# A change to a kernel

A Trainium2 kernel in Tile for eight cores. Each change is traced through the code before it is run; then its result is given, and at the end why.

## The inputs

From the reference program:

~~~python
kernel_name = 'mk_pixart_resid_d1_seqx_r4_2f8f26'
~~~

The reference program's inputs, by name, type and shape, before any split over the cores:

~~~text
x: bfloat16 [2, 1024, 256]
ctx_1024: bfloat16 [2, 154, 256]
condB_tau: bfloat16 [2]
fside_BxS2_0: bfloat16 [2, 154]
L0_xcond_Wq: bfloat16 [256, 256]
L0_xcond_bq: bfloat16 [256]
L0_xcond_Wk: bfloat16 [256, 256]
L0_xcond_bk: bfloat16 [256]
L0_xcond_Wv: bfloat16 [256, 256]
L0_xcond_bv: bfloat16 [256]
L0_xcond_Wo: bfloat16 [256, 256]
L0_xcond_bo: bfloat16 [256]
L0_ffn_router_w: bfloat16 [256, 8]
L0_ffn_router_b: bfloat16 [8]
L0_ffn_w1: bfloat16 [8, 256, 2048]
L0_ffn_b1: bfloat16 [8, 2048]
L0_ffn_w2: bfloat16 [8, 1024, 256]
L0_ffn_b2: bfloat16 [8, 256]
~~~

## The kernel

This version passes the check below.

~~~python
from contextlib import ExitStack
import numpy as np
from concourse import mybir
import concourse.bass as bass
from concourse.replica_groups import get_cc_xor_peer_info
BF = mybir.dt.bfloat16
F32 = mybir.dt.float32
I32 = mybir.dt.int32
U32 = mybir.dt.uint32
F16 = mybir.dt.float16
ALU = mybir.AluOpType
ACTF = mybir.ActivationFunctionType
AX = mybir.AxisListType
S = 154
SP = 160
CAP = 112
NH = 4 * CAP
W = 2 * NH
NWARM = 7
NFILL = 28
NKEEP = 2
NWAIT = 1
NTAIL = 3
POOL = [mybir.EngineType.Pool]
def input_shard_spec():
    return {"x": (None, ("core_a", "core_b", "hbm"), None)}
def kernel(tc, ins, outs):
    nc = tc.nc
    out = outs[0]
    x = ins["x"]
    V, A, T, G = nc.vector, nc.scalar, nc.tensor, nc.gpsimd
    with tc.sbuf_pool(name="cst", bufs=1) as cp, tc.sbuf_pool(name="wts", bufs=1) as wp, \
            tc.sbuf_pool(name="wk", bufs=2) as kp, \
            tc.psum_pool(name="ps", bufs=2) as pp:
        def tile_c(shape, dt, name):
            return cp.tile(shape, dt, name=name)
        class Chain:
            def __init__(self):
                self.prev = None
            def __call__(self, *a, **k):
                i = T.matmul(*a, skip_group_check=True, **k)
                if self.prev is not None:
                    tc.add_manual_dep(i.ins, self.prev.ins.name,
                                      mybir.DependencyInfo(mybir.DependencyClass.NoSync,
                                                           mybir.DependencyReason.DATA), reason="bank order")
                self.prev = i
                return i
        def after(i, j):
            tc.add_manual_dep(i.ins, j.ins.name,
                              mybir.DependencyInfo(mybir.DependencyClass.NoSync, mybir.DependencyReason.DATA),
                              reason="engine order")
        A.preload_act_table_set("natural_log_exp_and_others")
        ones = tile_c([128, 128], BF, "ones")
        V.memset(ones[:], 1.0)
        ident = tile_c([128, 128], BF, "ident")
        G.memset(ident[:], 1.0)
        G.affine_select(out=ident[:], in_=ident[:], compare_op=ALU.is_equal, fill=0.0, base=0,
                        pattern=[[-1, 128]], channel_multiplier=1)
        warm = pp.tile([128, 512], F32, name="warm", tag="sc3", bufs=1)
        for i in range(NWARM):
            T.matmul(warm[:], ones[:], ones[:].unsqueeze(1).to_broadcast([128, 4, 128]), start=True, stop=True)
        x_sb = tile_c([128, 2, 256], BF, "x_sb")
        ctx_sb = tile_c([128, 2, 256], BF, "ctx_sb")
        ctxr_sb = tile_c([26, 2, 256], BF, "ctxr_sb")
        wnat = {nm: tile_c([128, 2, 256], BF, "n" + nm) for nm in ("Wk", "Wq", "Wv", "Wo")}
        def wload(q, nm):
            q.dma_start(out=wnat[nm][:], in_=ins["L0_xcond_" + nm][:].rearrange("(j p) d -> p j d", p=128))
        taucol = tile_c([128, 2], BF, "taucol")
        drow2 = tile_c([128, 2, S], BF, "drow2")
        V.memset(drow2[:].rearrange("p b s -> p (b s)").bitcast(I32), 0x3F803F80)
        rw_sb = tile_c([128, 2, 8], BF, "rw_sb")
        nc.sync.dma_start(out=x_sb[:], in_=x[:].rearrange("b p d -> p b d"))
        nc.sync.dma_start(out=ctx_sb[:], in_=ins["ctx_1024"][:, 0:128, :].rearrange("b p d -> p b d"))
        wload(nc.sync, "Wk")
        nc.sync.dma_start(out=ctxr_sb[:], in_=ins["ctx_1024"][:, 128:154, :].rearrange("b p d -> p b d"))
        nc.sync.dma_start(out=taucol[:], in_=ins["condB_tau"][:].rearrange("(o b) -> o b", o=1).to_broadcast([128, 2]))
        wload(nc.sync, "Wq")
        wload(nc.sync, "Wv")
        wload(nc.sync, "Wo")
        nc.sync.dma_start(out=rw_sb[:], in_=ins["L0_ffn_router_w"][:].rearrange("(k p) e -> p k e", p=128))
        pidx = np.arange(128)
        cf = np.zeros((2, 128, 32), np.float32)
        cf[:, :, 0] = 0.25 * (pidx % 32 < 16)
        cf[:, :, 1] = 0.25 * (pidx % 32 == 16) + 1.0 * (pidx % 32 == 17)
        for h in range(4):
            cf[:, :, 2 + h] = (pidx // 32 == h)
            cf[:, :, 6 + h] = (pidx // 32 == h) * (pidx % 32 < 26)
        for h in range(2):
            cf[h, :, 10:18] = (np.arange(8)[None, :] + 4 * h) % 8
            cf[h, :, 18] = 4 * h
        cf[:, :, 19:27] = np.arange(8)[None, None, :]
        cst = tile_c([128, 32], F32, "cst")
        hmask = cst[:, 2:6]
        hones = cst[:, 6:10]
        brow = tile_c([128, 4, 256], BF, "brow")
        rbrow = tile_c([1, 8], BF, "rbrow")
        b1n = tile_c([128, 128], BF, "b1n")
        b2_sb = tile_c([8, 256], BF, "b2_sb")
        V.memset(brow[:, 3, :].bitcast(F32), 0.0)
        def rowload(i, nm):
            nc.gpsimd.dma_start(out=brow[0:1, i, :], in_=ins["L0_xcond_" + nm][:].rearrange("(o d) -> o d", o=1))
        nc.gpsimd.dma_start(out=drow2[0:1], in_=ins["fside_BxS2_0"][:].rearrange("(o b) s -> o b s", o=1))
        rowload(0, "bq")
        gplace = G.partition_id() % 2
        place = nc.sync.partition_id() % 2
        nc.gpsimd.dma_start(out=cst[:], in_=nc.inline_tensor(cf, name="cst_table")[
            bass.ds(gplace, 1)].rearrange("o p c -> (o p) c"))
        rowload(2, "bv")
        rowload(3, "bo")
        nc.gpsimd.dma_start(out=rbrow[:], in_=ins["L0_ffn_router_b"][:].rearrange("(o e) -> o e", o=1))
        V.memset(b1n[:].bitcast(F32), 0.0)
        nc.gpsimd.dma_start(out=b1n[0:64], in_=ins["L0_ffn_b1"][bass.ds(gplace * 4, 4)].rearrange("e (m c) -> (e m) c", c=128))
        nc.gpsimd.dma_start(out=b2_sb[0:4], in_=ins["L0_ffn_b2"][bass.ds(gplace * 4, 4)])
        nc.gpsimd.dma_start(out=b2_sb[4:8], in_=ins["L0_ffn_b2"][bass.ds(4 - gplace * 4, 4)])
        w1t = [wp.tile([128, 2, 2048], BF, name=f"w1_{e}") for e in range(8)]
        w2t = [wp.tile([128, 8, 256], BF, name=f"w2_{e}") for e in range(8)]
        def load_expert(q, t, src):
            w1v = ins["L0_ffn_w1"][src].rearrange("o (k p) (g f) -> p (o k) g f", p=128, g=2)
            t1v = w1t[t][:].rearrange("p k (g f) -> p k g f", g=2)
            w2v = ins["L0_ffn_w2"][src].rearrange("o (k p) f -> p (o k) f", p=128)
            loads = [q.dma_start(out=t1v[:, :, g, c * 512:(c + 1) * 512], in_=w1v[:, :, g, c * 512:(c + 1) * 512])
                     for c in range(2) for g in (1, 0)]
            return loads + [q.dma_start(out=w2t[t][:], in_=w2v)]
        for j in range(3):
            load_expert(nc.sync, j, bass.ds(place * 4 + j, 1))
        TWk = tile_c([128, 2, 16, 32], BF, "TWk")
        TWq = tile_c([128, 2, 16, 32], BF, "TWq")
        ctxR4 = tile_c([128, 2, 2, 4, 32], BF, "ctxR4")
        Kr = tile_c([128, 2, 4, 4, 32], BF, "Kr")
        qrow = tile_c([128, 16, 32], BF, "qrow")
        krow = tile_c([128, 16, 32], BF, "krow")
        trow = tile_c([128, 2, 128], BF, "trow")
        e0 = tile_c([128, 128], BF, "e0")
        epsc = tile_c([128, 1], F32, "epsc")
        Vp = tile_c([128, 2, 16, 17], BF, "Vp")
        x1 = tile_c([128, 2, 256], F32, "x1")
        def zero(t, *dims):
            V.memset(t[:].rearrange(*dims).bitcast(F32), 0.0)
        V.memset(epsc[:], 1e-5)
        zero(TWk, "p k h e -> p (k h e)")
        zero(TWq, "p k h e -> p (k h e)")
        st1 = tile_c([128, 2, 6], F32, "st1")
        mv1 = tile_c([128, 2, 2], F32, "mv1")
        rs1 = tile_c([128, 2], F32, "rs1")
        for b in range(2):
            V.bn_stats(st1[:, b], x_sb[:, b])
            V.bn_aggr(mv1[:, b], st1[:, b])
        A.activation(rs1[:], mv1[:, :, 1], ACTF.Ln, bias=epsc[:])
        A.activation(rs1[:], rs1[:], ACTF.Exp, scale=-0.5)
        V.scalar_tensor_tensor(rs1[:], rs1[:], 0.25, taucol[:], op0=ALU.mult, op1=ALU.mult)
        zero(krow, "p h e -> p (h e)")
        V.memset(krow[0:2, :, 17:18], -1.0)
        V.memset(krow[0:1, :, 17:18], 0.0)
        V.memset(krow[0:1, :, 16:17], 1.0)
        zero(qrow, "p h e -> p (h e)")
        V.memset(qrow[0:2, :, 16:17], 1.0)
        V.memset(qrow[0:1, :, 16:17], 0.0)
        V.memset(trow[:].rearrange("p b n -> p (b n)").bitcast(I32), 0x3E803E80)
        V.tensor_scalar(trow[0:1], taucol[0:1].unsqueeze(2).to_broadcast([1, 2, 128]), 0.25, None, op0=ALU.mult)
        A.activation(Kr[:].rearrange("p b t h s -> p (b t) (h s)"), ones[:].unsqueeze(1).to_broadcast([128, 8, 128]),
                     ACTF.Copy, scale=0.0)
        A.activation(ctxR4[:].rearrange("p k b h s -> p (k b) (h s)"),
                     ones[:].unsqueeze(1).to_broadcast([128, 4, 128]), ACTF.Copy, scale=0.0)
        zero(e0, "p n -> p n")
        V.memset(e0[0:1], 1.0)
        V.memset(Vp[:, :, :, 16:17], 1.0)
        tri = tile_c([128, 128], BF, "tri")
        G.memset(tri[:], 1.0)
        G.affine_select(out=tri[:], in_=tri[:], compare_op=ALU.is_gt, fill=0.0, base=0,
                        pattern=[[1, 128]], channel_multiplier=-1)
        iota = tile_c([128, 1024], F16, "iota")
        G.iota(iota[:], pattern=[[1, 1024]], base=0, channel_multiplier=0,
               allow_small_or_imprecise_dtypes=True)
        def pe_T(dst_ps, src, k_rows=128):
            return T.transpose(dst_ps, src, ident[0:k_rows, 0:k_rows])
        def wtrans(nm):
            ps = pp.tile([128, 2, 256], BF, name="psT", tag="tp")
            for k in range(2):
                for j in range(2):
                    pe_T(ps[:, k, j * 128:(j + 1) * 128], wnat[nm][:, j, k * 128:(k + 1) * 128])
            return ps
        ctxT = tile_c([128, 2, 2, S], BF, "ctxT")
        ps = pp.tile([128, 2, 2, 256], BF, name="psT", tag="tp")
        for b in range(2):
            for k in range(2):
                pe_T(ps[:, k, b, 0:128], ctx_sb[:, b, k * 128:(k + 1) * 128])
        for b in range(2):
            for k in range(2):
                pe_T(ps[:, k, b, 128:154], ctxr_sb[:, b, k * 128:(k + 1) * 128], 26)
        A.copy(ctxT[:].rearrange("p k b s -> p (k b) s"), ps[:, :, :, 0:S].rearrange("p k b s -> p (k b) s"))
        for k in range(2):
            G.tensor_copy(ctxR4[:, k, :, :, 0:26],
                          ctxT[:, k, :, 128:154].unsqueeze(2).to_broadcast([128, 2, 4, 26]))
        ps = wtrans("Wk")
        V.tensor_copy(TWk[:, :, :, 0:16], ps[:].rearrange("p k (h e) -> p k h e", e=16))
        xn = tile_c([128, 2, 256], BF, "xn")
        xnT = tile_c([128, 2, 256], BF, "xnT")
        for b in range(2):
            V.tensor_scalar(xn[:, b], x_sb[:, b], mv1[:, b, 0:1], rs1[:, b:b + 1], op0=ALU.subtract, op1=ALU.mult)
        V.tensor_copy(qrow[0:1, :, 0:16], brow[0:1, 0, :].rearrange("o (h e) -> o h e", e=16))
        ps = wtrans("Wq")
        A.copy(TWq[:, :, :, 0:16], ps[:].rearrange("p k (h e) -> p k h e", e=16))
        ps = pp.tile([128, 2, 256], BF, name="psT", tag="tp")
        for b in range(2):
            for k in range(2):
                pe_T(ps[:, k, b * 128:(b + 1) * 128], xn[:, b, k * 128:(k + 1) * 128])
        V.tensor_copy(xnT[:], ps[:])
        Kp = tile_c([128, 4, 2, S], BF, "Kp")
        Qa = tile_c([128, 4, 256], BF, "Qa")
        for t in range(4):
            ps = pp.tile([128, 2, S], F32, name="psK", tag=f"sc{t}", bufs=1)
            ch = Chain()
            for k in range(2):
                ch(ps[:], TWk[:, k].rearrange("p h e -> p (h e)")[:, t * 128:(t + 1) * 128],
                   ctxT[:, k], start=(k == 0), stop=False)
            ch(ps[:], krow[:].rearrange("p h e -> p (h e)")[:, t * 128:(t + 1) * 128], drow2[:],
               start=False, stop=True)
            A.copy(Kp[:, t], ps[:])
            G.tensor_tensor(Kr[:, :, t, :, 0:26],
                            Kp[:, t, :, 128:154].unsqueeze(2).to_broadcast([128, 2, 4, 26]),
                            hmask.unsqueeze(1).unsqueeze(3).to_broadcast([128, 2, 4, 26]), op=ALU.mult)
        for t in range(4):
            qps = pp.tile([128, 256], F32, name="psQ", tag="mm")
            ch = Chain()
            for k in range(2):
                ch(qps[:], TWq[:, k].rearrange("p h e -> p (h e)")[:, t * 128:(t + 1) * 128],
                   xnT[:, k, :], start=(k == 0), stop=False)
            ch(qps[:], qrow[:].rearrange("p h e -> p (h e)")[:, t * 128:(t + 1) * 128],
               trow[:].rearrange("p b n -> p (b n)"), start=False, stop=True)
            if t % 2 == 0:
                V.tensor_copy(Qa[:, t], qps[:])
            else:
                A.copy(Qa[:, t], qps[:])
        def score_mms(b, Q):
            psr = pp.tile([128, 4, 128], F32, name="psr", tag="mm")
            psm = [pp.tile([128, 4, 128], F32, name="psm", tag=f"sc{h}", bufs=1) for h in range(4)]
            for t in range(4):
                for h in range(4):
                    T.matmul(psm[h][:, t, :], Kp[h * 32:(h + 1) * 32, t, b, 0:128],
                             Q[h * 32:(h + 1) * 32, t, :],
                             start=True, stop=True, tile_position=(h * 32, 0))
            for t in range(4):
                T.matmul(psr[:, t, :], Kr[:, b, t].rearrange("p h s -> p (h s)"), Q[:, t, :],
                         start=True, stop=True)
            pm = kp.tile([128, 4, 4, 128], BF, name="pm")
            pr = kp.tile([128, 4, 128], BF, name="pr")
            for h in range(4):
                A.activation(pm[:, h], psm[h][:], ACTF.Exp)
            A.activation(pr[:], psr[:], ACTF.Exp)
            return pm, pr
        ps_b = [score_mms(0, Qa[:, :, 0:128])]
        Vr = tile_c([128, 2, 4, 4, 17], BF, "Vr")
        WvT = tile_c([128, 2, 256], BF, "WvT")
        WoT = tile_c([128, 2, 272], BF, "WoT")
        ps = wtrans("Wv")
        V.tensor_copy(WvT[:], ps[:])
        G.tensor_copy(Vr[:, :, :, :, 16].rearrange("p b t h -> p (b t) h"),
                      hones.unsqueeze(1).to_broadcast([128, 8, 4]))
        for b in range(2):
            ps = pp.tile([128, 512], F32, name="psV", tag="tp")
            ch = Chain()
            for k in range(2):
                ch(ps[:, 0:256], ctxT[:, k, b, 0:128], WvT[:, k], start=(k == 0), stop=(k == 1))
            for k in range(2):
                ch(ps[:, 256:512], ctxR4[:, k, b].rearrange("p h s -> p (h s)"), WvT[:, k],
                   start=(k == 0), stop=(k == 1))
            V.tensor_copy(Vp[:, b, :, 0:16], ps[:, 0:256].rearrange("p (h e) -> p h e", e=16))
            V.tensor_tensor(Vr[:, b, :, :, 0:16],
                            ps[:, 256:512].rearrange("p (t h e) -> p t h e", h=4, e=16),
                            hones.unsqueeze(1).unsqueeze(3).to_broadcast([128, 4, 4, 16]), op=ALU.mult)
        ps = wtrans("Wo")
        V.tensor_copy(WoT[:, :, 0:256], ps[:])
        ps = pp.tile([128, 2, 8], F32, name="psrw", tag="tp")
        ch = Chain()
        for k in range(2):
            ch(ps[:, 0], ones[:, 0:128], rw_sb[:, k], start=(k == 0), stop=(k == 1))
        ch(ps[:, 1], ones[0:1, 0:128], rbrow[:], start=False, stop=True)
        rwb = tile_c([128, 2, 8], F32, "rwb")
        V.tensor_copy(rwb[:], ps[:])
        rwf = tile_c([128, 2, 8], F32, "rwf")
        rwc = tile_c([128, 2, 2, 8], BF, "rwc")
        for k in range(2):
            V.scalar_tensor_tensor(rwf[:, k], rwb[:, 0], -1.0 / 256, rw_sb[:, k], op0=ALU.mult, op1=ALU.add)
        V.tensor_copy(rwc[:, 0], rwf[:])
        V.tensor_tensor(rwc[:, 1], rwf[:], rwc[:, 0], op=ALU.subtract)
        ps = pp.tile([128, 2, 8], F32, name="pswr", tag="tp")
        ch = Chain()
        for m in range(2):
            for j in range(2):
                for i in range(2):
                    ch(ps[:, m], wnat["Wo"][:, j, m * 128:(m + 1) * 128], rwc[:, i, j],
                       start=(m == 0 and j == 0 and i == 0), stop=(j == 1 and i == 1))
        wrf = tile_c([128, 2, 8], F32, "wrf")
        V.tensor_copy(wrf[:], ps[:])
        V.tensor_copy(WoT[:, :, 256:264], wrf[:])
        V.tensor_tensor(WoT[:, :, 264:272], wrf[:], WoT[:, :, 256:264], op=ALU.subtract)
        ps = pp.tile([128, 4], F32, name="psb", tag="tp")
        ch = Chain()
        for i in range(2):
            for k in range(2):
                ch(ps[:, 2 * i + k:2 * i + k + 1], brow[0:1, 2 + i, k * 128:(k + 1) * 128], ones[0:1, 0:1],
                   start=(i == 0 and k == 0), stop=True)
        bcol = tile_c([128, 4], BF, "bcol")
        V.tensor_copy(bcol[:], ps[:])
        bcb = tile_c([128, 4, 128], BF, "bcb")
        G.tensor_copy(bcb[:], bcol[:].unsqueeze(2).to_broadcast([128, 4, 128]))
        xT = tile_c([128, 2, 256], BF, "xT")
        ps = pp.tile([128, 2, 256], BF, name="psT", tag="tp")
        for b in range(2):
            for k in range(2):
                pe_T(ps[:, k, b * 128:(b + 1) * 128], x_sb[:, b, k * 128:(k + 1) * 128])
        V.tensor_copy(xT[:], ps[:])
        ps_b.append(score_mms(1, Qa[:, :, 128:256]))
        OT = tile_c([128, 2, 256], BF, "OT")
        xn2b = tile_c([128, 2, 256], BF, "xn2b")
        ixf = tile_c([128, 2], F32, "ixf")
        Mh = tile_c([128, 2, 8], BF, "Mh")
        ix8 = tile_c([128, 2, 8], U32, "ix8")
        pos0 = tile_c([128, 2], F32, "pos0")
        iot8 = tile_c([128, 8], U32, "iot8")
        capo = tile_c([1, 2, 8], BF, "capo")
        V.tensor_copy(iot8[:], cst[:, 10:18])
        V.tensor_scalar(capo[:], cst[0:1, 19:27].unsqueeze(1).to_broadcast([1, 2, 8]), float(CAP), None, op0=ALU.mult)
        rs = tile_c([128, 2, 16], F32, "rsum")
        rk = tile_c([128, 2], F32, "rk")
        rk2 = tile_c([128, 2], F32, "rk2")
        Sel0 = tile_c([128, 2, 2 * NH], BF, "Sel0")
        Xs = tile_c([128, W], BF, "Xs")
        XX = tile_c([128, 2, W], BF, "XX")
        ysz = tile_c([128, 4, 2, 256], BF, "ysz")
        yr = tile_c([128, 4, 256], BF, "yr")
        every = tile_c([128, 2, 8, 256], BF, "every")
        zcol = tile_c([128, 1], BF, "zcol")
        G.memset(zcol[:], 0.0)
        cnti = tile_c([128, 4], F32, "cnti")
        sgs = [tile_c([128, 4, CAP], BF, f"sgs{i}") for i in range(2)]
        yTs = [tile_c([128, 4, CAP], BF, f"yTs{i}") for i in range(2)]
        for t in sgs + yTs:
            G.memset(t[:].rearrange("p q n -> p (q n)").bitcast(F32), 0.0)
        SelT = tile_c([128, 8, 2, 128], BF, "SelT")
        MhT = tile_c([8, 2, 128], BF, "MhT")
        ysl = tile_c([128, 8, 256], BF, "ysl")
        fin = tile_c([128, 2, 256], BF, "fin")
        def attend(b, pm, pr):
            po = pp.tile([128, 16, 17], F32, name="po", tag="mm")
            ch = Chain()
            for h in range(4):
                for t in range(4):
                    ch(po[:, 4 * t + h, :], pm[:, h, t, :], Vp[:, b, 4 * t + h, :],
                       start=(t == 0 and h == 0), stop=False)
            for t in range(4):
                ch(po[:, 4 * t:4 * t + 4, :].rearrange("p h e -> p (h e)"), pr[:, t, :],
                   Vr[:, b, t].rearrange("p h e -> p (h e)"), start=False, stop=(t == 3))
            V.reciprocal(rs[:, b], po[:, :, 16])
            on = kp.tile([128, 16, 16], BF, name="on")
            V.tensor_tensor(on[:], po[:, :, 0:16], rs[:, b].unsqueeze(2).to_broadcast([128, 16, 16]), op=ALU.mult)
            pt = pp.tile([128, 2, 128], BF, name="pt", tag="tp")
            for k in range(2):
                pe_T(pt[:, k], on[:].rearrange("p h e -> p (h e)")[:, k * 128:(k + 1) * 128])
            V.tensor_copy(OT[:, :, b * 128:(b + 1) * 128], pt[:])
            px = pp.tile([128, 264], F32, name="px", tag=f"sc{b}", bufs=1)
            ch = Chain()
            lgc = px[:, 256:264]
            ch(px[:, 0:256], ident[:], x_sb[:, b], start=True, stop=False)
            ch(px[:, 0:256], e0[:], brow[:, 3, :], start=False, stop=False)
            for k in range(2):
                ch(px[:], bcb[:, k], WoT[:, k, 0:264], start=False, stop=False)
                ch(lgc, bcb[:, k], WoT[:, k, 264:272], start=False, stop=False)
                for i in range(2):
                    ch(lgc, xT[:, k, b * 128:(b + 1) * 128], rwc[:, i, k], start=False, stop=False)
                    ch(lgc, bcb[:, 2 + k], rwc[:, i, k], start=False, stop=False)
            for k in range(2):
                ch(px[:], OT[:, k, b * 128:(b + 1) * 128], WoT[:, k, 0:264], start=False, stop=False)
            for k in range(2):
                ch(lgc, OT[:, k, b * 128:(b + 1) * 128], WoT[:, k, 264:272], start=False, stop=(k == 1))
            st = kp.tile([128, 6], F32, name="st2")
            mv = kp.tile([128, 2], F32, name="mv2")
            rs2 = kp.tile([128, 1], F32, name="rs2")
            nmr = kp.tile([128, 1], F32, name="nmr")
            V.bn_stats(st[:], px[:, 0:256])
            V.bn_aggr(mv[:], st[:])
            A.activation(rs2[:], mv[:, 1:2], ACTF.Ln, bias=epsc[:])
            A.activation(rs2[:], rs2[:], ACTF.Exp, scale=-0.5)
            lg = kp.tile([128, 8], F32, name="lg")
            mx8 = kp.tile([128, 8], F32, name="mx8")
            V.scalar_tensor_tensor(lg[:], lgc, rs2[:], rwb[:, 1], op0=ALU.mult, op1=ALU.add)
            V.max(mx8[:], lg[:])
            V.max_index(ix8[:, b], mx8[:], lg[:])
            V.tensor_tensor(Mh[:, b], iot8[:], ix8[:, b, 0:1].to_broadcast([128, 8]), op=ALU.is_equal)
            V.tensor_scalar(nmr[:], mv[:, 0:1], rs2[:], -1.0, op0=ALU.mult, op1=ALU.mult)
            xa = A.activation(xn2b[:, b], px[:, 0:256], ACTF.Identity, scale=rs2[:], bias=nmr[:])
            return px, xa, ch.prev
        def ranks():
            pk = pp.tile([128, 3, 8], F32, name="pk", tag="mm")
            ch = Chain()
            ch(pk[:, 0:2].rearrange("p b e -> p (b e)"), ones[0:1, 0:128], capo[:].rearrange("p b e -> p (b e)"),
               start=True, stop=False)
            ch(pk[:, 0], tri[:], Mh[:, 0], start=False, stop=True)
            ch(pk[:, 1], ones[:, 0:128], Mh[:, 0], start=False, stop=False)
            ch(pk[:, 1], tri[:], Mh[:, 1], start=False, stop=True)
            for b in range(2):
                ch(pk[:, 2], ones[:, 0:128], Mh[:, b], start=False, stop=(b == 1))
            rt = kp.tile([128, 2, 8], F32, name="rt")
            for b in range(2):
                V.scalar_tensor_tensor(rt[:, b], pk[:, b], 0.0, Mh[:, b], op0=ALU.add, op1=ALU.mult,
                                       accum_out=pos0[:, b:b + 1])
            return pk
        def rank_only():
            G.tensor_copy(ixf[:], ix8[:, :, 0])
            G.tensor_scalar(rk[:], ixf[:], cst[:, 18:19], None, op0=ALU.subtract)
            G.tensor_scalar(rk2[:], rk[:], 0.0, 8.0, op0=ALU.is_lt, op1=ALU.mult)
            G.tensor_tensor(rk[:], rk[:], rk2[:], op=ALU.add)
            G.tensor_scalar(rk[:], rk[:], -float(CAP), None, op0=ALU.mult)
            G.tensor_tensor(rk[:], rk[:], pos0[:], op=ALU.add)
        def dispatch_pair():
            for c in (1, 0):
                for b in range(2):
                    V.tensor_scalar(Sel0[:, b, c * NH:(c + 1) * NH], iota[:, c * NH:(c + 1) * NH],
                                    pos0[:, b:b + 1], None, op0=ALU.is_equal)
            sent, mms = [], []
            for c in (1, 0):
                for m in range(2):
                    pg = pp.tile([128, NH], F32, name="pg", **(dict(tag="mm") if c else dict(tag=f"sc{2 + m}", bufs=1)))
                    for b in range(2):
                        i = T.matmul(pg[:], xn2b[:, b, m * 128:(m + 1) * 128], Sel0[:, b, c * NH:(c + 1) * NH],
                                     start=(b == 0), stop=(b == 1))
                        if mms:
                            after(i, mms[-1])
                        mms.append(i)
                    dst = Xs[:, m * NH:(m + 1) * NH] if c else XX[:, 0, m * NH:(m + 1) * NH]
                    i = V.tensor_copy(dst, pg[:]) if m == 0 else A.copy(dst, pg[:])
                    if c:
                        sent.append(i)
            return sent
        def dispatch(cap, pos):
            ns = 8 * cap
            NH = ns // 2
            Sel = kp.tile([128, 2, ns], BF, name=f"Sel{cap}", bufs=1)
            for c in range(2):
                for b in range(2):
                    last = V.tensor_scalar(Sel[:, b, c * NH:(c + 1) * NH], iota[:, c * NH:(c + 1) * NH],
                                           pos[:, b:b + 1], None, op0=ALU.is_equal)
            Xg = kp.tile([128, 2, ns], BF, name=f"Xg{cap}", bufs=1)
            for c in range(2):
                for m in range(2):
                    pg = pp.tile([128, NH], F32, name="pg", **(dict(tag=f"sc{2 + m}", bufs=1) if c else dict(tag="mm")))
                    for b in range(2):
                        T.matmul(pg[:], xn2b[:, b, m * 128:(m + 1) * 128], Sel[:, b, c * NH:(c + 1) * NH],
                                 start=(b == 0), stop=(b == 1))
                    if m == 0:
                        V.tensor_copy(Xg[:, m, c * NH:(c + 1) * NH], pg[:])
                    else:
                        A.copy(Xg[:, m, c * NH:(c + 1) * NH], pg[:])
            return Sel, Xg, last
        def later_round(cap, r):
            pos = kp.tile([128, 2], F32, name="pos")
            neg = kp.tile([128, 2], F32, name="neg")
            if r:
                V.tensor_scalar(rk[:], rk[:], -float(cap), None, op0=ALU.add)
            V.tensor_scalar(neg[:], rk[:], 0.0, 8192.0, op0=ALU.is_lt, op1=ALU.mult)
            V.tensor_scalar(pos[:], rk[:], float(cap), 8192.0, op0=ALU.is_ge, op1=ALU.mult)
            V.tensor_tensor(pos[:], pos[:], rk[:], op=ALU.add)
            V.tensor_tensor(pos[:], pos[:], neg[:], op=ALU.add)
            V.scalar_tensor_tensor(pos[:], ixf[:], float(cap), pos[:], op0=ALU.mult, op1=ALU.add)
            return pos
        def slot_major(cap, Sel, seq, e2):
            if e2 < 4:
                pt = pp.tile([128, 4, 128], BF, name="pst2", tag="sc3", bufs=1)
                for i in range(2):
                    for b in range(2):
                        e = 2 * e2 + i
                        seq(pe_T(pt[0:cap, 2 * i + b, :], Sel[:, b, e * cap:(e + 1) * cap]))
                V.tensor_copy(SelT[0:cap, 2 * e2:2 * e2 + 2].rearrange("p e b n -> p (e b) n"), pt[0:cap])
            else:
                pt = pp.tile([8, 2, 128], BF, name="pst3", tag="sc3", bufs=1)
                for b in range(2):
                    seq(pe_T(pt[:, b], Mh[:, b]))
                V.tensor_copy(MhT[:], pt[:])
        def experts(cap, Sel, Xg, b2, last, load_ext=None):
            ext = None
            prev = []
            def seq(i):
                if prev:
                    after(i, prev[-1])
                prev.append(i)
                return i
            def cols(ap, e, i=0, first=1):
                return ap if ext is None or e < first else ap.shape_from_register(ext[i][e])
            fin_ps = pp.tile([128, 2, 256], F32, name="finps", bufs=1, tag="sc0")
            pas = [pp.tile([128, 4, cap], F32, name=f"pa{i}", tag="mm") for i in range(2)]
            pgs = [pp.tile([128, 4, cap], F32, name=f"pgt{i}", tag="tp") for i in range(2)]
            spare = [pp.tile([128, 512], F32, name=f"pyT{i}", tag=f"sc{1 + i}", bufs=1) for i in range(2)]
            pyT = [t[:, 0:2 * cap].rearrange("p (d n) -> p d n", d=2) for t in spare]
            acts, yTs = {}, {}
            def up(e, half):
                if half == 0:
                    acts[e] = kp.tile([128, 8, cap], BF, name="act8", tag="act")
                for ps, off in ((pgs[half], 8), (pas[half], 0)):
                    for i in range(4):
                        m = off + half * 4 + i
                        dst = cols(ps[:, i], e)
                        seq(T.matmul(dst, b1n[:], cols(ident[:, 16 * e + m:16 * e + m + 1].to_broadcast([128, cap]), e, 1),
                                     start=True, stop=False))
                        for k in range(2):
                            seq(T.matmul(dst, w1t[e][:, k, m * 128:(m + 1) * 128],
                                         cols(Xg[:, k, e * cap:(e + 1) * cap], e), start=False, stop=(k == 1)))
                sg = kp.tile([128, 4, cap], BF, name=f"sg{cap}")
                A.activation(sg[:], pgs[half][:], ACTF.Sigmoid)
                V.tensor_tensor(acts[e][:, half * 4:half * 4 + 4], pas[half][:], sg[:], op=ALU.mult)
            def down(e, half):
                for d in range(2):
                    for m in range(4 * half, 4 * half + 4):
                        seq(T.matmul(cols(pyT[e % 2][:, d], e, 0, 2), w2t[e][:, m, d * 128:(d + 1) * 128],
                                     cols(acts[e][:, m], e, 0, 2), start=(m == 0 and d == 0), stop=(m == 7),
                                     skip_group_check=True))
                if half == 1:
                    yTs[e] = kp.tile([128, 2, cap], BF, name="yT8", tag="yT")
                    A.copy(yTs[e][:], pyT[e % 2])
            def turn(e):
                pt = pp.tile([128, 2, 128], BF, name="pyt", tag="sc3", bufs=1)
                for d in range(2):
                    seq(pe_T(pt[0:cap, d], yTs[e][:, d]))
                V.tensor_copy(ysl[0:cap, e], pt[0:cap].rearrange("p d n -> p (d n)"))
            def down_direct(e, half):
                for m in range(4 * half, 4 * half + 4):
                    seq(T.matmul(py[0:cap], acts[e][:, m], w2t[e][:, m], start=(m == 0), stop=(m == 7)))
                if half == 1:
                    A.copy(ysl[0:cap, e], py[0:cap])
            def keep_warm():
                for i in range(NKEEP):
                    seq(T.matmul(spare[0][:, 256:512], ident[:], x_sb[:, 0], start=False, stop=False,
                                 skip_group_check=True))
            def back(e):
                for b in range(2):
                    seq(T.matmul(fin_ps[:, b], SelT[0:cap, e, b], ysl[0:cap, e],
                                 start=(e == 0 and b == 0), stop=(e == 7), skip_group_check=True))
            up(0, 0)
            if load_ext is not None:
                ext = load_ext(prev[-1])
            up(0, 1)
            for e in range(7):
                up(e + 1, 0)
                if e > 0:
                    turn(e - 1)
                down(e, 0)
                if e > 1:
                    keep_warm()
                up(e + 1, 1)
                if e < 5:
                    slot_major(cap, Sel, seq, (0, 4, 1, 2, 3)[e])
                if e > 0:
                    back(e - 1)
                if e == 3 and b2:
                    for b in range(2):
                        seq(T.matmul(fin_ps[:, b], MhT[:, b], b2_sb[:], start=False, stop=False,
                                     skip_group_check=True))
                down(e, 1)
            py = pp.tile([128, 256], F32, name="py", tag="sc2", bufs=1)
            down_direct(7, 0)
            turn(6)
            keep_warm()
            down_direct(7, 1)
            back(6)
            back(7)
            for b in range(2):
                V.tensor_tensor(fin[:, b] if last else x1[:, b], fin_ps[:, b], x1[:, b], op=ALU.add)
        def experts_pair(seq, ext):
            pe, ae = ext
            pas = [pp.tile([128, 4, CAP], F32, name=f"pa{i}", tag="mm") for i in range(2)]
            pgs = [pp.tile([128, 4, CAP], F32, name=f"pgt{i}", tag="tp") for i in range(2)]
            pyT = pp.tile([128, 4, CAP], F32, name="pyT", tag="sc2", bufs=1)
            acts = {}
            Xv = [XX[:, :, k * NH:(k + 1) * NH].rearrange("p q (j n) -> p q j n", j=4) for k in range(2)]
            for t in pas:
                seq(T.matmul(t[:].rearrange("p q n -> p (q n)"), ident[:], zcol[:].to_broadcast([128, 4 * CAP]),
                             start=True, stop=True))
            def up(j, u):
                if u == 0:
                    acts[j] = kp.tile([128, 16, CAP], BF, name="act", tag="act")
                sg, pg, pa = sgs[u % 2], pgs[u % 2], pas[u % 2]
                for ps, off in ((pg, 8), (pa, 0)):
                    for i in range(2):
                        m = off + 2 * u + i
                        for k in range(2):
                            seq(T.matmul(ps[:, 2 * i:2 * i + 2].shape_from_register(pe[0][j]),
                                         w1t[j][:, k, m * 128:(m + 1) * 128],
                                         Xv[k][:, :, j].shape_from_register(pe[1][j]), start=(k == 0), stop=(k == 1)))
                for i in range(2):
                    A.activation(sg[:, 2 * i:2 * i + 2].shape_from_register(ae[0][j]),
                                 pg[:, 2 * i:2 * i + 2].shape_from_register(ae[0][j]), ACTF.Sigmoid,
                                 bias=b1T[:, j, 8 + 2 * u + i:9 + 2 * u + i])
                for i in range(2):
                    m = 2 * u + i
                    V.scalar_tensor_tensor(acts[j][:, 2 * m:2 * m + 2], pa[:, 2 * i:2 * i + 2],
                                           b1T[:, j, m:m + 1], sg[:, 2 * i:2 * i + 2], op0=ALU.add, op1=ALU.mult)
            def down(j, u):
                pyv = pyT[:].rearrange("p (q d) n -> p q d n", d=2)
                for m in range(2 * u, 2 * u + 2):
                    for d in range(2):
                        seq(T.matmul(pyv[:, :, d].shape_from_register(pe[2][j]), w2t[j][:, m, d * 128:(d + 1) * 128],
                                     acts[j][:, 2 * m:2 * m + 2].shape_from_register(pe[0][j]),
                                     start=(m == 0 and d == 0), stop=(m == 7), skip_group_check=True))
                if u == 3:
                    for c in ((slice(0, 4),) if j < 3 else (slice(2, 4), slice(0, 2))):
                        r = ae[1 if j < 3 else 0][j]
                        A.activation(yTs[j % 2][:, c].shape_from_register(r), pyT[:, c].shape_from_register(r),
                                     ACTF.Copy)
            def turn(j):
                pt = pp.tile([128, 2, 256], BF, name="pyt", tag="sc3", bufs=1)
                for q in (1, 0):
                    for d in range(2):
                        seq(pe_T(pt[0:CAP, q, d * 128:(d + 1) * 128], yTs[j % 2][:, 2 * q + d]))
                if j < 3:
                    V.tensor_copy(ysz[0:CAP, j], pt[0:CAP])
                else:
                    V.tensor_copy(ysz[0:CAP, j, 1], pt[0:CAP, 1])
                    A.copy(ysz[0:CAP, j, 0], pt[0:CAP, 0])
            def back(j):
                for b in range(2):
                    seq(T.matmul(pxs[b][:, 0:256], SelT[0:CAP, j, b], ysz[0:CAP, j, 0],
                                 start=False, stop=False, skip_group_check=True))
            for s in range(18):
                if s < 16:
                    up(s // 4, s % 4)
                if s >= 2:
                    down((s - 2) // 4, (s - 2) % 4)
                if s in (1, 3):
                    slots(2 + s // 2)
                if s == 4:
                    slots(4)
                if s == 6:
                    for b in range(2):
                        seq(T.matmul(pxs[b][:, 0:256], MhT[:, b], b2_sb[:], start=False, stop=False, skip_group_check=True))
                if s in (7, 11, 15):
                    turn(s // 4 - 1)
                if s in (9, 13, 17):
                    back(s // 4 - 2)
            keep_warm(1)
            turn(3)
        def exact_scores(b):
            Qf = kp.tile([128, 4, 128], BF, name="Qf", bufs=1)
            Mx = kp.tile([128, 16, 32], BF, name="Mxf", bufs=1)
            V.memset(Mx[:], 0.0)
            for t in range(4):
                s1 = [pp.tile([128, S], F32, name="s1", tag=f"sc{h}", bufs=1) for h in range(4)]
                for h in range(4):
                    T.matmul(s1[h][:], Qa[h * 32:(h + 1) * 32, t, b * 128:(b + 1) * 128],
                             Kp[h * 32:(h + 1) * 32, t, b, :],
                             start=True, stop=True, tile_position=(h * 32, 0))
                for h in range(4):
                    V.tensor_reduce(out=Mx[:, 4 * t + h, 17:18], in_=s1[h][:], axis=AX.X, op=ALU.max)
            pmx = pp.tile([128, 4, 128], BF, name="pmx", tag="tp")
            for t in range(4):
                pe_T(pmx[:, t], Mx[:, 4 * t:4 * t + 4, :].rearrange("p h e -> p (h e)"))
            V.tensor_tensor(Qf[:], pmx[:], Qa[:, :, b * 128:(b + 1) * 128], op=ALU.add)
            return score_mms(b, Qf[:])
        G.memset(every[:].rearrange("p b r d -> p (b r d)").bitcast(F32), 0.0)
        stack = ExitStack()
        cc = stack.enter_context(tc.collective(replica_groups=[list(range(8))], sems=8,
                                               shared_outs=[XX[:, 1], yr[0:CAP], every[:], cnti[:]]))
        pxs, xas, lasts = zip(*[attend(b, *ps_b[b]) for b in range(2)])
        after(A.preload_act_table_set("sigmoid_and_others"), xas[1])
        warm = pp.tile([128, 256], F32, name="warm", tag="tp")
        for i in range(NFILL):
            after(T.matmul(warm[:], ident[:], x_sb[:, 0], start=True, stop=True), lasts[0])
        pb1 = pp.tile([128, 128], BF, name="pb1", tag="tp")
        pe_T(pb1[:], b1n[:])
        b1T = tile_c([128, 4, 16], F32, "b1T")
        V.tensor_copy(b1T[:].rearrange("p j m -> p (j m)"), pb1[:, 0:64])
        okm = tile_c([128, 32], F32, "okm")
        okm2 = tile_c([128, 32], F32, "okm2")
        bad = tile_c([128, 1], F32, "bad")
        badb = tile_c([128, 2], BF, "badb")
        G.tensor_scalar(okm[:], rs[:].rearrange("p b h -> p (b h)"), 1e-20, None, op0=ALU.is_ge)
        G.tensor_scalar(okm2[:], rs[:].rearrange("p b h -> p (b h)"), 1e20, None, op0=ALU.is_le)
        G.tensor_tensor(okm[:], okm[:], okm2[:], op=ALU.mult)
        V.tensor_reduce(out=bad[:], in_=okm[:], axis=AX.X, op=ALU.min)
        V.tensor_scalar(badb[:, 0:1], bad[:], -1.0, 1.0, op0=ALU.mult, op1=ALU.add)
        pk = ranks()
        cnto = tile_c([128, 2, 4], F32, "cnto")
        cmax = tile_c([128, 1], F32, "cmax")
        V.tensor_scalar(cnto[:].rearrange("p q j -> p (q j)"), pk[:, 2], 1.0, float(CAP), op0=ALU.max, op1=ALU.min)
        V.tensor_reduce(out=cmax[:], in_=pk[:, 2], axis=AX.X, op=ALU.max)
        V.tensor_scalar(badb[:, 1:2], cmax[:], float(CAP), None, op0=ALU.is_gt)
        sent = dispatch_pair()
        def to_peer(arm, dst, src, sem):
            p = get_cc_xor_peer_info(arm.logical, 1, node_id_4=arm.node_id_4)
            cc.remote_dma(dst, src, remote_sem=cc.sems[sem], pid=p.peer_pid,
                          routing_id=p.peer_routing_id, dma_engine_mask=p.peer_dma_mask)
        for arm in tc.SwitchCoreId(POOL, n=128):
            to_peer(arm, cnti[:], cnto[:, 1], 7)
            to_peer(arm, XX[:, 1], Xs[:], 0)
        cc.wait_inc(cc.sems[7], 16, acquire=[cnti[:]])
        cc.wait_inc(cc.sems[0], 16, acquire=[XX[:, 1]])
        for i in load_expert(nc.sync, 3, bass.ds(place * 4 + 3, 1)):
            for e in sent:
                tc.add_manual_dep(i.ins, e.ins.name,
                                  mybir.DependencyInfo(mybir.DependencyClass.Sync, mybir.DependencyReason.DATA),
                                  reason="behind the exchange")
        prev = []
        def seq(i):
            if prev:
                after(i, prev[-1])
            prev.append(i)
            return i
        def slots(l2):
            pt = pp.tile([128, 4, 128], BF, name="pst2", tag="sc2" if l2 == 0 else "sc3", bufs=1)
            if l2 == 4:
                for b in range(2):
                    seq(pe_T(pt[0:8, b], Mh[:, b]))
                V.tensor_copy(MhT[:], pt[0:8, 0:2])
                return
            for i in range(2):
                for b in range(2):
                    l = 2 * l2 + i
                    seq(pe_T(pt[0:CAP, 2 * i + b, :], Sel0[:, b, l * CAP:(l + 1) * CAP]))
            dst = SelT[0:CAP, 2 * l2:2 * l2 + 2].rearrange("p e b n -> p (e b) n")
            if l2 % 2 == 0:
                V.tensor_copy(dst, pt[0:CAP])
            else:
                A.copy(dst, pt[0:CAP])
        pfl = pp.tile([128, 2], F32, name="pfl", tag="tp")
        T.matmul(pfl[:], ones[:, 0:128], badb[:], start=True, stop=True)
        ctl = tile_c([1, 5], I32, "ctl")
        V.tensor_reduce(out=ctl[0:1, 4:5], in_=pfl[0:1], axis=AX.X, op=ALU.max)
        V.tensor_tensor(ctl[0:1, 0:4], cnti[0:1], cnto[0:1, 0], op=ALU.max)
        slots(0)
        slots(1)
        def keep_warm(n):
            w = pp.tile([128, 512], F32, name="warm", tag="sc2", bufs=1)
            for i in range(n):
                seq(T.matmul(w[:], ident[:], Sel0[:, 0, 0:512], start=True, stop=True))
        keep_warm(NWAIT)
        *ns, flag = nc.values_load_multi_w_load_instructions(
            ctl[0:1, :], skip_runtime_bounds_check_because="clamped to 1..CAP, 0..256 where they are written")[1]
        pe = [[T.shape_register(4 * i + j) for j in range(4)] for i in range(3)]
        T.move_shape(pe[0], [[(1, n), (CAP, 2)] for n in ns])
        T.move_shape(pe[1], [[(1, n), (W, 2)] for n in ns])
        T.move_shape(pe[2], [[(1, n), (2 * CAP, 2)] for n in ns])
        ae = [[A.shape_register(4 * i + j) for j in range(4)] for i in range(2)]
        for r, q in zip(ae, (2, 4)):
            A.move_shape(r, [[(1, n), (CAP, q)] for n in ns])
        experts_pair(seq, (pe, ae))
        for arm in tc.SwitchCoreId(POOL, n=128):
            for j in range(4):
                to_peer(arm, yr[0:CAP, j], ysz[0:CAP, j, 1], 1 + j)
        for j in range(4):
            cc.wait_inc(cc.sems[1 + j], 16, acquire=[yr[0:CAP, j]])
        rank_only()
        def back_own(y, l, stop=False):
            for b in range(2):
                seq(T.matmul(pxs[b][:, 0:256], SelT[0:CAP, l, b], y, start=False, stop=(stop and b == 1),
                             skip_group_check=True))
        for j in range(3):
            back_own(yr[0:CAP, j], 4 + j)
        back_own(ysz[0:CAP, 3, 0], 3)
        keep_warm(NTAIL)
        back_own(yr[0:CAP, 3], 7, True)
        V.tensor_copy(fin[:, 0], pxs[0][:, 0:256])
        A.copy(fin[:, 1], pxs[1][:, 0:256])
        with tc.If(flag > 0, preferred_fallthrough_block=False):
            for e in range(8):
                load_expert(nc.sync, e, slice(e, e + 1))
            nc.sync.dma_start(out=b1n[:], in_=ins["L0_ffn_b1"][:].rearrange("e (m c) -> (e m) c", c=128))
            for b in range(2):
                px, _, _ = attend(b, *exact_scores(b))
                V.tensor_copy(x1[:, b], px[:, 0:256])
            ranks()
            rank_only()
            for r in range(2):
                pos = later_round(128, r)
                Sel, Xg, _ = dispatch(128, pos)
                experts(128, Sel, Xg, r == 0, r == 1)
        for arm in tc.SwitchCoreId(POOL, n=128):
            r = arm.logical % 8
            p = get_cc_xor_peer_info(arm.logical, r, node_id_4=arm.node_id_4)
            for b in range(2):
                cc.remote_dma(every[:, b, r], fin[:, b], remote_sem=cc.sems[5 + b], pid=p.peer_pid,
                              routing_id=p.peer_routing_id, dma_engine_mask=p.peer_dma_mask)
            if r == 0:
                for b in range(2):
                    cc.wait_inc(cc.sems[5 + b], 4 * 16 + 4 * 8, acquire=[every[:, b]])
        stack.close()
        for b in range(2):
            (nc.sync if b == 0 else nc.scalar).dma_start(
                out=out[b].rearrange("(r p) d -> p r d", p=128), in_=every[:, b])
~~~

## The check

Each version is built for the chip and then run in the instruction-level simulator with its race detector on. The run must end, and the outputs must be finite and agree with the reference within bounds. A version can fail by a data race, a semaphore race, a deadlock, NaN or inf, wrong values, a read of memory that it has not written, or a refusal by the build. The simulator fills memory that was never written with NaN and refuses most reads of bytes that still belong to an earlier tile. Tile gives a tile its slot at its first write; tiles of one tag take their slots in the order in which the code first writes them, while other ready work may be reordered; a deadlock over slots is found when the kernel is built. The race detector takes semaphore waits and drains, with what follows from them, as order. Queue order serves between TensorE's matmuls and transposes, except in the row-tile case below; on another engine it does not order a compute instruction's write after an earlier compute instruction's read, whatever the distance. It also counts as data races, when nothing orders them, two engines on one PSUM bank and 32-partition quadrant, reads included; two matmuls from different row tiles of one tiling mode into one bank and quadrant; and two Pool instructions in which different Q7 cores both read or both write the same 16 partitions, the cores being counted from each operand's start partition. A wait on an engine's compute instruction covers its earlier compute instructions. Most reads of SBUF or PSUM bytes last written under another tensor's name are refused, padding included.

## Change 1, to the kernel above

~~~diff
--- before.py
+++ after.py
@@ -2,6 +2,7 @@
 import numpy as np
 from concourse import mybir
 import concourse.bass as bass
+from concourse.dve_ops import TENSOR_ADD_SAT, TENSOR_MUL_SAT
 from concourse.replica_groups import get_cc_xor_peer_info
 BF = mybir.dt.bfloat16
 F32 = mybir.dt.float32
@@ -16,11 +17,13 @@
 CAP = 112
 NH = 4 * CAP
 W = 2 * NH
+CS = CAP + 8
+FMAX = 3.4028234e38
 NWARM = 7
 NFILL = 28
 NKEEP = 2
 NWAIT = 1
-NTAIL = 3
+NTAIL = 1
 POOL = [mybir.EngineType.Pool]
 def input_shard_spec():
     return {"x": (None, ("core_a", "core_b", "hbm"), None)}
@@ -49,6 +52,8 @@
             tc.add_manual_dep(i.ins, j.ins.name,
                               mybir.DependencyInfo(mybir.DependencyClass.NoSync, mybir.DependencyReason.DATA),
                               reason="engine order")
+        creg = {q: {k: q.to_reg(k) for k in ks} for q, ks in (
+            (T, (1, 2, CAP, W, 2 * CAP)), (A, (1, 2, 4, CAP, CS)), (V, (0, 1, 4, CAP, CS)))}
         A.preload_act_table_set("natural_log_exp_and_others")
         ones = tile_c([128, 128], BF, "ones")
         V.memset(ones[:], 1.0)
@@ -333,9 +338,10 @@
         zcol = tile_c([128, 1], BF, "zcol")
         G.memset(zcol[:], 0.0)
         cnti = tile_c([128, 4], F32, "cnti")
-        sgs = [tile_c([128, 4, CAP], BF, f"sgs{i}") for i in range(2)]
+        sgs = [tile_c([128, 4, CS], BF, f"sgs{i}") for i in range(2)]
+        pbs = [tile_c([128, 4, CAP], F32, f"pbs{i}") for i in range(2)]
         yTs = [tile_c([128, 4, CAP], BF, f"yTs{i}") for i in range(2)]
-        for t in sgs + yTs:
+        for t in yTs:
             G.memset(t[:].rearrange("p q n -> p (q n)").bitcast(F32), 0.0)
         SelT = tile_c([128, 8, 2, 128], BF, "SelT")
         MhT = tile_c([8, 2, 128], BF, "MhT")
@@ -565,15 +571,12 @@
             for b in range(2):
                 V.tensor_tensor(fin[:, b] if last else x1[:, b], fin_ps[:, b], x1[:, b], op=ALU.add)
         def experts_pair(seq, ext):
-            pe, ae = ext
+            pe, ae, ve = ext
             pas = [pp.tile([128, 4, CAP], F32, name=f"pa{i}", tag="mm") for i in range(2)]
             pgs = [pp.tile([128, 4, CAP], F32, name=f"pgt{i}", tag="tp") for i in range(2)]
             pyT = pp.tile([128, 4, CAP], F32, name="pyT", tag="sc2", bufs=1)
             acts = {}
             Xv = [XX[:, :, k * NH:(k + 1) * NH].rearrange("p q (j n) -> p q j n", j=4) for k in range(2)]
-            for t in pas:
-                seq(T.matmul(t[:].rearrange("p q n -> p (q n)"), ident[:], zcol[:].to_broadcast([128, 4 * CAP]),
-                             start=True, stop=True))
             def up(j, u):
                 if u == 0:
                     acts[j] = kp.tile([128, 16, CAP], BF, name="act", tag="act")
@@ -586,13 +589,16 @@
                                          w1t[j][:, k, m * 128:(m + 1) * 128],
                                          Xv[k][:, :, j].shape_from_register(pe[1][j]), start=(k == 0), stop=(k == 1)))
                 for i in range(2):
-                    A.activation(sg[:, 2 * i:2 * i + 2].shape_from_register(ae[0][j]),
+                    A.activation(sg[:, 2 * i:2 * i + 2, 0:CAP].shape_from_register(ae[1][j]),
                                  pg[:, 2 * i:2 * i + 2].shape_from_register(ae[0][j]), ACTF.Sigmoid,
-                                 bias=b1T[:, j, 8 + 2 * u + i:9 + 2 * u + i])
-                for i in range(2):
-                    m = 2 * u + i
-                    V.scalar_tensor_tensor(acts[j][:, 2 * m:2 * m + 2], pa[:, 2 * i:2 * i + 2],
-                                           b1T[:, j, m:m + 1], sg[:, 2 * i:2 * i + 2], op0=ALU.add, op1=ALU.mult)
+                                 bias=b1T[:, j, 8 + 2 * u + i, 0:1])
+                V.custom_op(TENSOR_ADD_SAT, out=pbs[u % 2][:].shape_from_register(ve[0][j]),
+                            in0=pa[:].shape_from_register(ve[0][j]),
+                            in1=b1T[:, j, 2 * u:2 * u + 2].rearrange("p m r -> p (m r)").unsqueeze(2).to_broadcast(
+                                [128, 4, CAP]).shape_from_register(ve[2][j]), s0=FMAX, s1=-FMAX)
+                V.custom_op(TENSOR_MUL_SAT, out=acts[j][:, 4 * u:4 * u + 4].shape_from_register(ve[0][j]),
+                            in0=pbs[u % 2][:].shape_from_register(ve[0][j]),
+                            in1=sg[:, :, 0:CAP].shape_from_register(ve[1][j]), s0=FMAX, s1=-FMAX)
             def down(j, u):
                 pyv = pyT[:].rearrange("p (q d) n -> p q d n", d=2)
                 for m in range(2 * u, 2 * u + 2):
@@ -602,7 +608,7 @@
                                      start=(m == 0 and d == 0), stop=(m == 7), skip_group_check=True))
                 if u == 3:
                     for c in ((slice(0, 4),) if j < 3 else (slice(2, 4), slice(0, 2))):
-                        r = ae[1 if j < 3 else 0][j]
+                        r = ae[2 if j < 3 else 0][j]
                         A.activation(yTs[j % 2][:, c].shape_from_register(r), pyT[:, c].shape_from_register(r),
                                      ACTF.Copy)
             def turn(j):
@@ -635,7 +641,6 @@
                     turn(s // 4 - 1)
                 if s in (9, 13, 17):
                     back(s // 4 - 2)
-            keep_warm(1)
             turn(3)
         def exact_scores(b):
             Qf = kp.tile([128, 4, 128], BF, name="Qf", bufs=1)
@@ -665,8 +670,8 @@
             after(T.matmul(warm[:], ident[:], x_sb[:, 0], start=True, stop=True), lasts[0])
         pb1 = pp.tile([128, 128], BF, name="pb1", tag="tp")
         pe_T(pb1[:], b1n[:])
-        b1T = tile_c([128, 4, 16], F32, "b1T")
-        V.tensor_copy(b1T[:].rearrange("p j m -> p (j m)"), pb1[:, 0:64])
+        b1T = tile_c([128, 4, 16, 2], F32, "b1T")
+        V.tensor_copy(b1T[:].rearrange("p j m r -> p (j m) r"), pb1[:, 0:64].unsqueeze(2).to_broadcast([128, 64, 2]))
         okm = tile_c([128, 32], F32, "okm")
         okm2 = tile_c([128, 32], F32, "okm2")
         bad = tile_c([128, 1], F32, "bad")
@@ -723,7 +728,7 @@
         T.matmul(pfl[:], ones[:, 0:128], badb[:], start=True, stop=True)
         ctl = tile_c([1, 5], I32, "ctl")
         V.tensor_reduce(out=ctl[0:1, 4:5], in_=pfl[0:1], axis=AX.X, op=ALU.max)
-        V.tensor_tensor(ctl[0:1, 0:4], cnti[0:1], cnto[0:1, 0], op=ALU.max)
+        ready = V.tensor_tensor(ctl[0:1, 0:4], cnti[0:1], cnto[0:1, 0], op=ALU.max)
         slots(0)
         slots(1)
         def keep_warm(n):
@@ -734,13 +739,18 @@
         *ns, flag = nc.values_load_multi_w_load_instructions(
             ctl[0:1, :], skip_runtime_bounds_check_because="clamped to 1..CAP, 0..256 where they are written")[1]
         pe = [[T.shape_register(4 * i + j) for j in range(4)] for i in range(3)]
-        T.move_shape(pe[0], [[(1, n), (CAP, 2)] for n in ns])
-        T.move_shape(pe[1], [[(1, n), (W, 2)] for n in ns])
-        T.move_shape(pe[2], [[(1, n), (2 * CAP, 2)] for n in ns])
-        ae = [[A.shape_register(4 * i + j) for j in range(4)] for i in range(2)]
-        for r, q in zip(ae, (2, 4)):
-            A.move_shape(r, [[(1, n), (CAP, q)] for n in ns])
-        experts_pair(seq, (pe, ae))
+        def shapes(q, base, kinds):
+            one, *kinds = [creg[q][k] for k in [1]] + kinds
+            out = []
+            for i, (s0, s1, n1) in enumerate(kinds):
+                r = [q.shape_register(base + 4 * i + j) for j in range(4)]
+                q.move_shape(r, [[(creg[q][s0], n), (creg[q][s1], creg[q][n1]), (one, one), (one, one)] for n in ns])
+                out.append(r)
+            return out
+        pe = shapes(T, 0, [(1, CAP, 2), (1, W, 2), (1, 2 * CAP, 2)])
+        ae = shapes(A, 0, [(1, CAP, 2), (1, CS, 2), (1, CAP, 4)])
+        ve = shapes(V, 0, [(1, CAP, 4), (1, CS, 4), (0, 1, 4)])
+        experts_pair(seq, (pe, ae, ve))
         for arm in tc.SwitchCoreId(POOL, n=128):
             for j in range(4):
                 to_peer(arm, yr[0:CAP, j], ysz[0:CAP, j, 1], 1 + j)
~~~

### Trace

1. The hunks, in diff order.
   - Import of `TENSOR_ADD_SAT` and `TENSOR_MUL_SAT`.
   - `CS = 120` and `FMAX` are added; `NTAIL` goes from 3 to 1.
   - `creg` adds constant registers on TensorE, ScalarE and VectorE.
   - `sgs` widens to `[128, 4, CS]` BF. `pbs`, two `[128, 4, CAP]` F32 tiles, is new. The zero fill now covers only `yTs`.
   - `experts_pair` takes `ve`, and the zero matmuls into `pas` (tag `mm`) go.
   - Sigmoid writes `sg` through `ae[1]`. Two custom ops replace two `scalar_tensor_tensor`.
   - The `yTs` evacuation uses `ae[2]`, and `keep_warm(1)` (tag `sc2`) goes.
   - `b1T` doubles to `[128, 4, 16, 2]`.
   - `ready` names an existing instruction. `shapes` builds 12 shape registers per engine.

2. Constants and registers. `shapes` looks up `[1]` and then each `s0, s1, n1`.
   - TensorE needs 1, 2, 112, 896 and 224; its tuple `(1, 2, CAP, W, 2 * CAP)` has all five.
   - ScalarE needs 1, 2, 4, 112 and 120, all present. VectorE needs 0, 1, 4, 112 and 120, all present.
   - Indices run over 0..11, the range that TensorE already used. `FMAX` lies 6.6e30 below the fp32 maximum, under half its spacing of about 2e31, so it rounds to that maximum and stays finite.

3. Are the unzeroed columns of `sgs` ever read? For j = 0, u = 0, the ScalarE writes cover rows 0:2 and 2:4 at step 120, `n` columns each. The multiply reads `sg[:, :, 0:CAP].shape_from_register(ve[1][j])`: step 1 count n, step 120 count 4. Those are the same bytes. The last trip, j = 3, u = 3, uses `sgs[1]` with expert 3's own n on both sides. No gap appears there.

4. Are the unzeroed columns of `pas` read? The old VectorE instruction read all 112 columns, which is why zero matmuls stood there. The new add reads `pa[:].shape_from_register(ve[0][j])`: step 112 count 4, n columns. The matmuls write `ps[:, 2 * i:2 * i + 2]` through `pe[0][j]`, step 112 count 2, for i = 0 and 1. Together they cover the four rows that are read.
   The start flag of the i = 1 group clears bits over the bank, but the i = 0 group is complete by then, and the Trainium skill's PSUM page says that data is kept.

5. Does the bias line up? Row 2i + q of `pa` holds hidden block m = 2u + i of rank half q. `b1T[:, j, 2 * u:2 * u + 2]` flattened is (m0, r0), (m0, r1), (m1, r0), (m1, r1), both r equal by the broadcast copy. `ve[2]` walks step 0 for n and step 1 for 4, which gives row 2i + q the bias of m = 2u + i. The Sigmoid bias `b1T[:, j, 8 + 2 * u + i, 0:1]` is one F32 per partition. The values agree with the old formula.

6. Operand placement. The add has one PSUM input (`pa`) and one SBUF input (`b1T`); the multiply has two SBUF inputs. All start at partition 0, so the quadrant rule is met, and only one tensor input comes from PSUM. `pbs` is F32 in SBUF, and the product goes to BF `acts`, also in SBUF. Legality of a shape register on these custom ops rests on builder code that is not printed.

7. Are the later reads of `acts` and `pyT` within what was written? `down` reads `acts[j][:, 2 * m:2 * m + 2]` through `pe[0][j]`, n columns of two rows. The multiply wrote rows 4u..4u+3 with the same n. Slot reuse at j = 2 with a different n touches only its own n. `yTs` through `ae[2]` has step 112 count 4, as the old `ae[1]` had. For j = 3, `ae[0]` covers two rows per slice, twice. `turn` reads full rows, and `yTs` keeps its zero fill.

8. Slot order after the removals. In tag `mm`, `pa0` is first written in `up(0, 0)` and `pa1` in `up(0, 1)`; the earlier holders `pk` and the two `pg` tiles have ended with their VectorE and ScalarE reads. In `sc2`, `pyT` is followed directly by `keep_warm(NTAIL)`, after its last ScalarE reads. Nothing read what the removed warm matmuls wrote, and no `wait_inc` count changes.

9. Does SBUF still hold everything? Sizes are bytes per partition, padded to 32.
   - `wts`: 8 × 8192 + 8 × 4096 = 98304.
   - `cst`, through `b2_sb`: 512 (`ones`, `ident`) + 3072 (`x_sb`, `ctx_sb`, `ctxr_sb`) + 4096 (`wnat`) + 32 + 640 + 32 + 128 + 2048 + 32 + 256 + 512 = 11360.
   - `TWk` through `x1`: 2048 + 2048 + 1024 + 2048 + 1024 + 1024 + 512 + 256 + 32 + 1088 + 2048 = 13152, giving 24512.
   - `st1`, `mv1`, `rs1` 128; `tri` 256; `iota` 2048; `ctxT` 1248; `xn`, `xnT` 2048; `Kp` 2464; `Qa` 2048; `Vr` 1088; `WvT` 1024; `WoT` 1088; router tiles 256; `bcol` 32; `bcb` 1024; `xT` 1024. That is 15776, giving 40288.
   - `OT`, `xn2b` 2048; small index tiles 416; `Sel0` 3584; `Xs` 1792; `XX` 3584; `ysz` 4096; `yr` 2048; `every` 8192; `zcol`, `cnti` 64. That is 25824, giving 66112.
   - `sgs` 1920; `pbs` 3584; `yTs` 1792; `SelT` 4096; `MhT` 512; `ysl` 4096; `fin` 1024; `b1T` 512; `okm` to `ctl` 416. That is 17952, giving 84064.
   - `wk`, two slots unless `bufs=1`: `pm` 8192; `pr` 2048; `on` 1024; nine 32-byte tags or fewer bytes (`st2`, `mv2`, `rs2`, `nmr`, `lg`, `mx8`, `pos`, `neg`) 512; `rt` 128; `act` 7168; `Sel128` 4096; `Xg128` 4096; `sg128` 2048; `yT` 1024; `Qf` 1024; `Mxf` 1024. That is 32384.
   Total: 98304 + 84064 + 32384 = 214752.

10. A correction of wording in step 9: the small `wk` group is eight tags, 8 × 64 = 512, so the sum stands. The Trainium skill's SBUF page gives 224 KiB less 16 KiB of descriptor scratch, about 208 KiB or 212992 bytes. The total is 1760 over.
    The kernel before the change has smaller `sgs` (128 less), no `pbs` (3584) and a smaller `b1T` (256): 214752 − 3968 = 210784, which fits and agrees with its passing. Dropping the 32-byte padding saves well under 1 KiB, so padding does not decide it. All three pools are open together, each `cst` tile has its own name and slot, and no tag added here is shared.

11. Weighing. Data flow, bias layout, written ranges and slot order hold in steps 2 to 8. The one fault found is space: `pbs` pushes SBUF past about 208 KiB, and allocation precedes any run, so it would be met first on every schedule. The reservation is that the usable size is given as approximate and the excess is under 2 KiB. The forecast is that the build refuses the kernel for lack of SBUF space.

Verdict before the run: the build refuses it (chance of passing: 33 in 100).

### Result

The version was refused by the build.

~~~text
ValueError: Not enough space for pool "wk" with 31.625 kb per partition, max_allocated=0 in MemoryType.SB. There was 29.75 kb per partition left
Pool allocated at kernel.py:44
~~~

## Trying a fix

Steps 9 to 11 found this. Pool `wk` wants 31.625 kb, step 9's 32384 bytes; 29.75 kb was left, so 1920 bytes are missing. The 3584 bytes of `pbs` must go; tag `pm` holds two 4096-byte slots, idle between `attend` and `exact_scores`.

~~~diff
--- before.py
+++ after.py
@@ -340,5 +340,4 @@
         cnti = tile_c([128, 4], F32, "cnti")
         sgs = [tile_c([128, 4, CS], BF, f"sgs{i}") for i in range(2)]
-        pbs = [tile_c([128, 4, CAP], F32, f"pbs{i}") for i in range(2)]
         yTs = [tile_c([128, 4, CAP], BF, f"yTs{i}") for i in range(2)]
         for t in yTs:
@@ -573,4 +572,5 @@
         def experts_pair(seq, ext):
             pe, ae, ve = ext
+            pbs = [kp.tile([128, 4, CAP], F32, name=f"pbs{i}", tag="pm") for i in range(2)]
             pas = [pp.tile([128, 4, CAP], F32, name=f"pa{i}", tag="mm") for i in range(2)]
             pgs = [pp.tile([128, 4, CAP], F32, name=f"pgt{i}", tag="tp") for i in range(2)]
~~~

Without `pbs` in `cst`, 33.25 kb remain for `wk`, which still asks for 31.625 kb because 1792 bytes fit each `pm` slot. Both attention tiles are read before `up(0, 0)`, and both `pbs` tiles end before `exact_scores` takes new ones, so no slot cycle arises. Each read uses the written `n` columns. The remaining risk is a fault hidden behind allocation, chiefly in the custom ops with shape registers. Chance of passing: 76 in 100.

The patched version passed the check.

The run confirms that the build accepts the kernel once `pbs` uses the `pm` slots; the patched version was not run on a chip. The patch cures the fault and keeps both buffers and the whole change; the other 384 bytes of growth stay. "The 3584 bytes of `pbs` must go" is too strong: 1920 freed bytes would do. The 4096 bytes of `ysl`, idle outside the `tc.If` arm, could also have lent room, untested.

## Why change 1 failed

A pool must fit in what the other open pools leave. That rule comes from the message; the SBUF page of the Trainium skill supplies only the approximate total. What protected the kernel before the change was its slack: with 3968 bytes less in `cst`, 34432 bytes would have been left, 2048 more than the pool asks for.

On a chip. The build refuses this version, so no program exists and nothing reaches a chip.

The trace in hindsight. Steps 9 and 10 decided it, and by the right cause.

Step 10's "The total is 1760 over" is false: the builder was 1920 short. The trace's other two pools make 182368, which under 212992 leaves 30624, 160 more than the builder had; no printed line accounts for those 160, and the page's limit is approximate.

Step 9's "nine 32-byte tags" is eight, as step 10 corrected.

The result settles the doubt over that approximate limit. Step 6 left the custom ops' shape registers open; the patched version keeps them and passed, so the builder accepts them.

To carry over. When a change to a nearly full kernel adds or widens tiles with slots of their own, add up every open pool, with each tag's slots counted, in bytes per partition and check whether a tile or a tag's slot idle on that path can lend its bytes.
